# A change to a kernel

A Trainium2 kernel in raw Bass. Each change is traced through the code before it is run; then its result is given, and at the end why.

## The inputs

From the reference program:

~~~python
kernel_name = 'mk_decoder_preln_d1_seqx_r8_5bb291'
~~~

The reference program's inputs, by name, type and shape:

~~~text
x: float32 [8, 256, 128]
ctx_1024: float32 [8, 256, 128]
L0_attn_norm_w: float32 [128]
L0_attn_Wq: float32 [128, 1024]
L0_attn_Wkv: float32 [128, 2048]
L0_attn_Wout: float32 [1024, 128]
L0_attn_Wg: float32 [128, 16]
L0_ffn_Wg: float32 [128, 12]
L0_ffn_Wup: float32 [12, 128, 512]
L0_ffn_bup: float32 [12, 512]
L0_ffn_Wdown: float32 [12, 512, 128]
L0_ffn_bdown: float32 [12, 128]
~~~

## The kernel

This version passes the check below. Parts that the changes do not touch are left out, as marked.

~~~python
from contextlib import ExitStack
import numpy as np
import concourse.bass as bass
from concourse import mybir
F32 = mybir.dt.float32
F32R = mybir.dt.float32r
BF16 = mybir.dt.bfloat16
I32 = mybir.dt.int32
ALU = mybir.AluOpType
ACT = mybir.ActivationFunctionType
AX = mybir.AxisListType
P = 128
B, S, D = 8, 256, 128
T = S // P
NT = B * T
H, DH = 16, 64
PAIRS = H // 2
BLOCKS = 3
RH, RD = 16, 8
HALF = RH * RD * RD // 2
E, HID, TOPK = 12, 512, 3
HC = HID // P
N = B * S
SLOTS = 256
HALVES = SLOTS // P
TILES = (N * TOPK + E * (SLOTS - 1)) // SLOTS
EARLY = -(-((B - 2) * S * TOPK - E * (SLOTS - 1)) // SLOTS)
LATE = TILES - EARLY
DEPTH = 6
ROUNDS = -(-LATE // DEPTH)
CAP = N + SLOTS
PAD = S + SLOTS
ROWS = E * CAP + SLOTS
ROW = D + 2
SKIP = 1 << 20
FOUT = 4
SCALE = DH ** -0.5
NEG = -3.0e38
FOUND = 3.0e38
LN_EPS = 1e-5
RMS_EPS = float(np.finfo(np.float32).eps)
MAGIC = float(0x5F3759DF)
MAX8 = 8
LGW = E + MAX8
def retention_tables():
# ... lines 46 to 53 left out
    sign = np.tile([-1.0, 1.0], half)
# ... lines 55 to 59 left out
    return np.stack(out).reshape(4, T, P, D).transpose(2, 0, 1, 3).astype(np.float32).copy()
def bc(ap, dim, n):
    shape = list(ap.shape)
    return ap.unsqueeze(dim).broadcast_to(shape[:dim] + [n] + shape[dim:])
def decoder(nc, x, ctx, norm_w, wq, wkv, wout, wg, f_wg, f_wup, f_bup, f_wdown, f_bdown, tables, out):
    with ExitStack() as stack:
        def sb(name, shape, dt=F32):
            return stack.enter_context(nc.sbuf_tensor(name, shape, dt))
        def bank(name):
            return stack.enter_context(nc.psum_tensor(name, [P, 512], F32))
        def sem(name):
            return stack.enter_context(nc.semaphore(name))
        x_all = sb("x_all", [P, NT, D])
        wq_sb = sb("wq_sb", [P, H * DH])
        wkv_sb = sb("wkv_sb", [P, 2 * H * DH])
        wout_sb = sb("wout_sb", [P, PAIRS, D])
        wg_sb = sb("wg_sb", [P, H])
# ... lines 77 to 80 left out
        bup_rows = sb("bup_rows", [E * HC, P])
        wqk_hi = sb("wqk_hi", [P, 2, H * DH], F32R)
        wqk_lo = sb("wqk_lo", [P, 2, H * DH], F32R)
        wv_hi = sb("wv_hi", [P, H * DH], F32R)
        wv_lo = sb("wv_lo", [P, H * DH], F32R)
        xT_hi = sb("xT_hi", [P, S], F32R)
        xT_lo = sb("xT_lo", [P, S], F32R)
        xN = sb("xN", [P, S])
        xN_hi = sb("xN_hi", [P, S], F32R)
        xN_lo = sb("xN_lo", [P, S], F32R)
        qk = sb("qk", [P, 2, S])
        ident = sb("ident", [P, P])
        ident16 = sb("ident16", [P, P], BF16)
        mask16 = sb("mask16", [P, 2, P], BF16)
        tri = sb("tri", [P, P])
        ones = sb("ones", [P, P])
        tri_r = sb("tri_r", [P, P], F32R)
        ones_r = sb("ones_r", [P, P], F32R)
        st6 = sb("st6", [P, NT, 6])
        mv = sb("mv", [P, NT, 2])
        rs1 = sb("rs1", [P, NT])
        ms = sb("ms", [P, NT])
        nwt = sb("nwt", [P, NT])
        nwa = sb("nwa", [P, NT])
        nwy = sb("nwy", [P, NT])
        xrn = sb("xrn", [P, T, D])
        gexp = sb("gexp", [P, T, H])
        gate1 = sb("gate1", [P, T, H])
        gate = sb("gate", [P, T, H])
        v_sb = sb("v_sb", [P, T, H, DH])
        nmx = sb("nmx", [P, 2, 2, 2])
        p_sb = sb("p_sb", [P, 2, 2, BLOCKS * P])
        pT = sb("pT", [P, 2, 2, (BLOCKS + 1) * P])
        total = sb("total", [P, 2, T, 2])
        rr = sb("rr", [P, T, 2])
        rg = sb("rg", [P, 2, T, P])
        oT = sb("oT", [P, PAIRS, T, P])
        x1b = sb("x1b", [P, T, D])
        x2b = sb("x2b", [P, T, D])
        bst = sb("bst", [P, T, 6])
        bmv = sb("bmv", [P, T, 2])
        brs = sb("brs", [P, T])
        brs3 = sb("brs3", [P, T])
        xn2 = sb("xn2", [P, T, D])
        xc3 = sb("xc3", [P, T, D])
        xn3 = sb("xn3", [P, T, D])
        xn3T = sb("xn3T", [P, S])
        ctx_b = sb("ctx_b", [P, T, D])
        kq1 = sb("kq1", [P, T, D])
        kq2 = sb("kq2", [P, T, D])
        kt = sb("kt", [P, T, D])
        qt = sb("qt", [P, T, D])
        kv = sb("kv", [P, T, 2, HALF])
# ... lines 134 to 195 left out
        xgT_hi = sb("xgT_hi", [P, 2, SLOTS], F32R)
        xgT_lo = sb("xgT_lo", [P, 2, SLOTS], F32R)
        with nc.sbuf_tensor("kv_hi", [P, T, 2, HALF], F32R) as kv_hi, nc.sbuf_tensor("kv_lo", [P, T, 2, HALF], F32R) as kv_lo:
            pass
        hT = sb("hT", [P, 2, HC, SLOTS])
        y_in = sb("y_in", [P, TOPK * FOUT * D])
        y_sb = sb("y_sb", [P, DEPTH, HALVES, D])
        y3 = [a[:, 0:TOPK * FOUT * D].rearrange("p (k n d) -> p k n d", k=TOPK, n=FOUT) for a in (
            wkv_sb, y_in,
            p_sb[:, :, :, :].rearrange("p a h k -> p (a h k)"), pT[:, :, :, :].rearrange("p a h k -> p (a h k)"))]
        kv_last = wkv_sb[:, :].rearrange("p (t a n) -> p t a n", t=T, a=2)
        spare = sb("spare", [P, 1])
        spare_p = sb("spare_p", [P, 3 + T * TOPK])
        sc = stack.enter_context(nc.psum_tensor("sc", [P, 3, 512], F32))
        zb = bank("zb")
        tb = [bank("tb_a"), bank("tb_b")]
        ob = bank("ob")
        xb = bank("xb")
        ffn_up = [[sc[:, 0, :], sc[:, 2, :]], tb]
        ffn_T = sc[:, 1, :]
        def state_bank(b, half):
            return ob if b == B - 1 and half else xb
        def ffn_out(n):
            return ob if n > 1 and n % 2 == 0 else zb
        FIRST, OTHERS = slice(0, P), slice(P, H * DH)
        LAST_CHAIN = 3
        def score_bank(w, h):
            return 1 if h else 2 * w
        def score_place(w, h):
            return score_bank(w, h) - w
        ld_x, ld_xs, ld_wq, ld_wk, ld_wv, ld_wo, ld_n, ld_g, ld_tab, ld_bd, ld_ctx, stored = (
            sem(n) for n in ("ld_x", "ld_xs", "ld_wq", "ld_wk", "ld_wv", "ld_wo", "ld_n", "ld_g", "ld_tab", "ld_bd", "ld_ctx", "stored"))
        ld_e = [sem(f"ld_e{u}") for u in range(DEPTH)]
        ld_d = [sem(f"ld_d{u}") for u in range(DEPTH)]
        scattered = [sem(f"scattered{u}") for u in range(DEPTH)]
        dispatched, padded, ld_y = sem("dispatched"), sem("padded"), [sem(f"ld_y{c}") for c in range(NT // FOUT)]
        consts = sem("consts")
        consts_v = sem("consts_v")
# ... lines 234 to 239 left out
        v_nm, v_split, v_xlo, v_rg, v_norm, v_V, v_x1, v_x2, v_xn2, v_ret, v_xc3, v_xn3, v_lg, v_dl, v_xrn, v_chain = (
            sem(n) for n in ("v_nm", "v_split", "v_xlo", "v_rg", "v_norm", "v_V", "v_x1", "v_x2", "v_xn2", "v_ret", "v_xc3", "v_xn3",
                             "v_lg", "v_dl", "v_xrn", "v_chain"))
        a_P, a_PA, a_qk, a_hi_wv, a_PT, a_V, a_xT, a_xN, a_ge, a_xn3T, a_el = (
            sem(n) for n in ("a_P", "a_PA", "a_qk", "a_hi_wv", "a_PT", "a_V", "a_xT", "a_xN", "a_ge", "a_xn3T", "a_el"))
        a_kv, v_kv = sem("a_kv"), sem("v_kv")
        p_kv, p_q, p_sum, p_ret, p_pack, p_keep, p_cell, p_chain = (
            sem(n) for n in ("p_kv", "p_q", "p_sum", "p_ret", "p_pack", "p_keep", "p_cell", "p_chain"))
        pe_CNT, v_hit, v_filled, v_slot, v_pad, v_first, v_plan, v_fin = (sem(n) for n in ("pe_CNT", "v_hit", "v_filled", "v_slot", "v_pad", "v_first", "v_plan", "v_fin"))
        f_row = sem("f_row")
        f_T, f_hi, f_w, f_xg, f_up, f_gelu, f_dn, f_y, f_out = (
            sem(n) for n in ("f_T", "f_hi", "f_w", "f_xg", "f_up", "f_gelu", "f_dn", "f_y", "f_out"))
        xs = nc.dram_tensor("tokens_by_expert", (ROWS, ROW), F32, kind="Internal").ap()
        ys = nc.dram_tensor("results_by_token", (TOPK * N, D), F32, kind="Internal").ap()
        def at(b, per, k):
            if isinstance(b, tuple):
                return b[0] * per + (b[1] * per + k)
            return b * per + k
        def wait(eng, s, value):
            if not isinstance(value, int) or value > 0:
                eng.wait_ge(s, value)
        def back(b):
            return (b[0], b[1] - 1) if isinstance(b, tuple) else b - 1
        def after(b):
            return (b[0], b[1] + 1) if isinstance(b, tuple) else b + 1
        def tile_of(b, t):
            return (b[0] * T + (b[1] * T + t)) if isinstance(b, tuple) else b * T + t
        def lagged(cur, prev, s, lag):
            b = cur if s >= lag else prev
            if b is None:
                return None
            return b, (s - lag) % PAIRS
        block = stack.enter_context(nc.Block())
        @block.sync
        def _(sp):
            x_v = x.rearrange("b (t p) d -> p (b t) d", p=P)
            sp.dma_start(x_all[:, 0:T, :], x_v[:, 0:T, :]).then_inc(ld_x, 16)
            sp.dma_start(wkv_sb[:, 0:H * DH], wkv[:, 0:H * DH]).then_inc(ld_wk, 16)
            sp.dma_start(wkv_sb[:, H * DH:], wkv[:, H * DH:]).then_inc(ld_wv, 16)
            sp.dma_start(x_all[:, T:NT, :], x_v[:, T:NT, :]).then_inc(ld_xs, 16)
            sp.dma_start(tab[:, :, :, :], tables).then_inc(ld_tab, 16)
            sp.dma_start(ctx_b[:, :, :], ctx[0].rearrange("(t p) d -> p t d", p=P)).then_inc(ld_ctx, 16)
# ... lines 282 to 286 left out
            with sp.Fori(0, B - 1) as i:
                sp.wait_ge(p_kv, at((i, 1), T, 0))
                sp.dma_start(ctx_b[:, :, :], ctx_v[bass.ds(i + 1, 1)].rearrange("a p t d -> p (a t) d")).then_inc(ld_ctx, 16)
            dn_v = f_wdown.rearrange("e (c p) d -> e p c d", p=P)
# ... lines 291 to 328 left out
            for c in range(NT // FOUT):
                n = slice(c * FOUT, (c + 1) * FOUT)
                sp.wait_ge(f_out, c + 1)
                sp.dma_start(out_v[:, n, :], x_all[:, n, :]).then_inc(stored, 16)
            sp.wait_ge(stored, 16 * (NT // FOUT))
            for u in range(DEPTH):
                sp.wait_ge(scattered[u], len(range(u, TILES, DEPTH)) * HALVES * 16)
        @block.gpsimd
        def _(pool):
# ... lines 338 to 370 left out
            LINKS = 3 + 1 + 3
            BASE = 6
            def rotate(b, link0, src, dst, which):
                c, s = tab[:, 2 * which], tab[:, 2 * which + 1]
                def pairs(a):
                    return a.rearrange("p t (n two) -> p t n two", two=2)
                pool.tensor_tensor(kq1[:, :, :], src[:, :, :], c, ALU.mult).then_inc(p_chain, 1)
                for a, o in ((0, 1), (1, 0)):
                    pool.tensor_tensor(pairs(kq2[:, :, :])[:, :, :, a], pairs(src[:, :, :])[:, :, :, o],
                                       pairs(s)[:, :, :, a], ALU.mult).then_inc(p_chain, 1)
                pool.wait_ge(p_chain, at(b, LINKS, BASE + link0 + 3))
                return pool.tensor_tensor(dst[:, :, :], kq1[:, :, :], kq2[:, :, :], ALU.add)
            def keys(b, at_b, link0):
                pool.wait_ge(ld_ctx, at(b, 16, 16))
                rotate(at_b, link0, ctx_b, kt, 1).then_inc(p_chain, 1)
            def outer(b):
                wait(pool, pe_RET, at(b, 4, 0))
                keys(b, b, 0)
                pool.wait_ge(p_chain, at(b, LINKS, BASE + 4))
                for t in range(T):
                    products(t, kv).then_inc(p_kv, 1)
            def products(t, into):
                k = kt[:, t, :].rearrange("p (h d) -> p h d", h=RH)
                v = ctx_b[:, t, :].rearrange("p (h e) -> p h e", h=RH)
                o = into[:, t, :, :].rearrange("p a (h d e) -> p (a h) d e", d=RD, e=RD)
                return pool.tensor_tensor(o, bc(k, 3, RD), bc(v, 2, RD), ALU.mult)
            def retained(b, t):
                for half in range(2):
                    pool.wait_ge(v_ret, at(b, 4, 2 * t + half + 1))
                    n = 2 * (2 * t + half)
                    q4, q2 = sum4[:, :, :], sum2[:, :, :]
                    pr = prod[:, half, :].rearrange("p (n d) -> p n d", d=RD)
                    pool.tensor_tensor(q4, pr[:, :, 0:4], pr[:, :, 4:8], ALU.add).then_inc(p_sum, 1)
                    pool.wait_ge(p_sum, at(b, 8, n + 1))
                    pool.tensor_tensor(q2, q4[:, :, 0:2], q4[:, :, 2:4], ALU.add).then_inc(p_sum, 1)
                    pool.wait_ge(p_sum, at(b, 8, n + 2))
                    pool.tensor_tensor(ret[:, t, half * 64:(half + 1) * 64], q2[:, :, 0], q2[:, :, 1], ALU.add).then_inc(p_ret, 1)
            def queries(b, link0=4):
                if b == B - 2:
                    pool.wait_ge(p_chain, at(b, LINKS, BASE + link0))
                pool.wait_ge(v_xn2, at(b, 1, 1))
                rotate(b, link0, xn2, qt, 0).then_inc(p_q, 1)
            def carry(n):
                return pool.tensor_tensor(spare_p[:, n:n + 1], tri[:, 0:1], tri[:, 0:1], ALU.mult)
            def pack(b):
                pool.wait_ge(v_xn3, at(b, 1, 1))
                wait(pool, dispatched, at(b, 16 * T * TOPK, 16))
                carry(0)
                for t in range(T):
                    ins = pool.tensor_copy(packed[:, t, :, 0:D], bc(xn3[:, t, :], 1, TOPK))
                ins.then_inc(p_pack, 1)
            def send(b, n):
                t, k = divmod(n, TOPK)
                pool.indirect_dma_start(
                    out=xs, out_offset=bass.IndirectOffsetOnAxis(ap=slot_i[:, t, k:k + 1], axis=0),
                    in_=packed[:, t, k, :], in_offset=None).then_inc(dispatched, 16)
            def begin(b):
                if b == B - 1:
                    pool.wait_ge(padded, E * 16)
                pool.wait_ge(v_slot, at(b, 1, 1))
                pool.wait_ge(p_pack, at(b, 1, 1))
                carry(1)
            def dispatch(b):
                begin(b)
                for n in range(T * TOPK):
                    send(b, n)
            def keep(b):
                pool.wait_ge(v_x2, at(b, 1, 1))
                carry(2)
                pool.tensor_copy(x_all[:, bass.ds(tile_of(b, 0), T), :], x2b[:, :, :]).then_inc(p_keep, 1)
            def first_half(b, cur):
                begin(b)
                send(b, 0)
                pool.wait_ge(v_norm, at(cur, PAIRS, 1))
                carry(4)
                send(b, 1)
                pool.wait_ge(v_nm, at(cur, PAIRS, 4))
                carry(5)
                send(b, 2)
            def batch(b, older):
                queries(b)
                if older is not None:
                    send(older, 3)
                for t in range(T):
                    retained(b, t)
                    if older is not None:
                        send(older, 4 + t)
                keep(b)
                pack(b)
                outer(after(b))
                first_half(b, after(after(b)))
            outer(0)
            batch(0, None)
            with pool.Fori(0, B - 3) as i:
                batch((i, 1), (i, 0))
            keys(B - 1, B - 2, 4)
            queries(B - 2, 8)
            send(B - 3, 3)
            retained(B - 2, 0)
            send(B - 3, 4)
            for t in range(T):
                products(t, kv_last).then_inc(p_kv, 1)
            retained(B - 2, 1)
            send(B - 3, 5)
            keep(B - 2)
            pack(B - 2)
            def scatter(n):
                u = n % DEPTH
                pool.wait_ge(p_cell, n + 1)
                pool.wait_ge(f_y, n + 1)
                carry(3).then_inc(p_cell, 1)
                for a in range(HALVES):
                    pool.indirect_dma_start(
                        out=ys, out_offset=bass.IndirectOffsetOnAxis(ap=row_i[:, u, a:a + 1], axis=0),
                        in_=y_sb[:, u, a, :], in_offset=None,
                        bounds_check=TOPK * N - 1, oob_is_err=False).then_inc(scattered[u], 16)
            begin(B - 2)
            for n in range(3):
                send(B - 2, n)
            queries(B - 1)
            send(B - 2, 3)
            retained(B - 1, 0)
            scatter(0)
            send(B - 2, 4)
# ... lines 495 to 502 left out
        def _(act):
# ... lines 504 to 506 left out
            def high_q(c):
                act.activation(wqk_hi[:, 0, c], wq_sb[:, c], ACT.Copy, scale=SCALE).then_inc(a_wqk, 1)
            def high_k(c):
                act.activation(wqk_hi[:, 1, c], wkv_sb[:, c], ACT.Copy).then_inc(a_wqk, 1)
            def xT_out(b):
                act.wait_ge(pe_XT, at(b, 1, 1))
                act.activation(xN[:, :], zb[:, S:2 * S], ACT.Copy, scale=normw_sb[:, 0:1])
                act.activation(xN_hi[:, :], zb[:, S:2 * S], ACT.Copy, scale=normw_sb[:, 0:1]).then_inc(a_xN, 1)
            def next_x(b):
                act.wait_ge(v_xlo, at(b, 1, 1))
                if b != 0:
                    act.wait_ge(pe_Z, at(back(b), PAIRS, PAIRS))
                act.activation(xT_hi[:, :], xN_hi[:, :], ACT.Copy)
                act.activation(xT_lo[:, :], xN_lo[:, :], ACT.Copy).then_inc(a_xT, 1)
            def qk_out(b, s):
                act.wait_ge(pe_Z, at(b, PAIRS, s + 1))
                act.activation(qk[:, :, :].rearrange("p h j -> p (h j)"), zb[:, :], ACT.Copy).then_inc(a_qk, 1)
            def probs(b, s):
                act.wait_ge(v_nm, at(b, PAIRS, s + 1))
                w = s % 2
                for h in (1, 0):
                    k, n = score_bank(w, h), score_place(w, h)
                    act.activation(p_sb[:, w, h, 0:P], sc[:, k, S:S + P], ACT.Exp, bias=nmx[:, w, 0, n:n + 1],
                                   accum_out=total[:, w, 0, h:h + 1])
                    act.activation(p_sb[:, w, h, P:3 * P], sc[:, k, 0:S], ACT.Exp, bias=nmx[:, w, 1, n:n + 1],
                                   accum_out=total[:, w, 1, h:h + 1]).then_inc(a_PA if h else a_P, 1)
            def pT_out(b, s):
                act.wait_ge(pe_T, at(b, PAIRS, s + 1))
                wait(act, v_norm, at(b, PAIRS, s - 1))
                for h in range(2):
                    ins = act.activation(pT[:, s % 2, h, :], tb[h][:, :], ACT.Copy)
                ins.then_inc(a_PT, 1)
            def v_out(b, n, src, t, half):
                act.wait_ge(pe_V, at(b, 4, n))
                act.activation(v_sb[:, t, half * 8:half * 8 + 8, 0:DH], src[:, :].rearrange("p (h d) -> p h d", h=8), ACT.Copy).then_inc(a_V, 1)
            def kv_high(b, t):
                act.wait_ge(p_kv, at(b, T, t + 1))
                act.activation(kv_hi[:, t, :, :], kv[:, t, :, :], ACT.Copy).then_inc(a_kv, 1)
            def step(cur, prev, nxt, s):
                split = cur is not None and prev is not None and s == 2
                if split:
                    kv_high(prev, 0)
                if cur is not None and s + 1 < PAIRS:
                    qk_out(cur, s + 1)
                    if split:
                        kv_high(prev, 1)
                elif cur is not None and nxt is not None:
                    qk_out(nxt, 0)
                if prev is not None and s == 7:
                    act.wait_ge(pe_XN, at(prev, 1, 1))
                    act.activation(xn3T[:, :], xb[:, 0:S], ACT.Copy).then_inc(a_xn3T, 1)
                if cur is not None:
                    if s == 7 and nxt is not None:
                        next_x(nxt)
                    if s == 0:
                        act.wait_ge(pe_G, at(cur, 1, 1))
                        act.activation(gexp[:, :, :].rearrange("p t h -> p (t h)"), xb[:, 32:32 + T * H], ACT.Exp, scale=-1.0).then_inc(a_ge, 1)
                    probs(cur, s)
                if (w := lagged(cur, prev, s, 1)) and (cur is not None or s < 1):
                    pT_out(*w)
                if s == 3 and nxt is not None:
                    xT_out(nxt)
                if cur is not None:
                    if s == 1:
                        v_out(cur, 2, xb, 0, 0)
                        v_out(cur, 4, tb[1], 1, 0)
                if prev is not None:
                    if s == 7:
                        act.wait_ge(v_dl, at(prev, 1, 1))
                        act.activation(el[:, :, :], dl[:, :, :], ACT.Exp).then_inc(a_el, 1)
# ... lines 577 to 586 left out
            act.wait_ge(ld_wv, 16)
            act.activation(wv_hi[:, :], wkv_sb[:, H * DH:], ACT.Copy).then_inc(a_hi_wv, 1)
            for s in range(PAIRS):
                if s == 4:
# ... lines 591 to 602 left out
            def gelu(n):
                if n == EARLY:
                    act.wait_ge(v_plan, 1)
                table, k = (first_plan, n) if n < EARLY else (plan, n - EARLY)
                x = act.value_load(table[0:1, 1, k:k + 1], min_val=0, max_val=E - 1)
                for j in range(2):
                    act.wait_ge(f_up, 2 * n + j + 1)
                    for m in range(2):
                        c = 2 * j + m
                        ins = act.activation(hT[:, n % 2, c, :], ffn_up[n % 2][j][:, m * SLOTS:(m + 1) * SLOTS],
                                             ACT.Gelu, bias=bup_sb[:, bass.ds(x, 1), c:c + 1].rearrange("p a c -> p (a c)"))
                    ins.then_inc(f_gelu, 1)
            def up_high(n):
                u = n % DEPTH
                act.wait_ge(ld_e[u], (n // DEPTH + 1) * 32)
                act.activation(wup_hi[:, n % 2, :], wup_sb[:, u, :], ACT.Copy).then_inc(f_w, 1)
            def tokens_high(n):
                act.wait_ge(f_T, n + 1)
                act.activation(xgT_hi[:, n % 2, :], ffn_T[:, 0:SLOTS], ACT.Copy).then_inc(f_hi, 1)
            def tile(n):
                if n + 1 < TILES:
                    up_high(n + 1)
                    tokens_high(n + 1)
                gelu(n)
# ... lines 627 to 639 left out
        def _(pe):
            pe.wait_ge(consts, 1)
            def x_T(b):
                pe.wait_ge(v_xrn, at(b, 1, 1))
                for t in range(T):
                    ins = pe.transpose(zb[:, S + t * P:S + (t + 1) * P], xrn[:, t, :], ident[:, :])
                ins.then_inc(pe_XT, 1)
            def split_product(o, lhs, rhs, last):
                for n, (l, m) in enumerate(((0, 0), (0, 1), (1, 0))):
                    ins = pe.matmul(o, lhs[l], rhs[m], start=(n == 0), stop=(last and n == 2), skip_group_check=True)
                return ins
# ... lines 651 to 700 left out
            def weigh(b, s):
                pe.wait_ge(a_PT, at(b, PAIRS, s + 1))
                wait(pe, v_norm, at(b, PAIRS, s))
                if s == 0:
                    pe.wait_ge(v_V, at(b, 2, 2))
                    pe.wait_ge(a_V, at(b, 2, 2))
                for t in range(T):
                    for h in range(2):
                        ins = pe.matmul(ob[h * DH:(h + 1) * DH, t * P:S], v_sb[:, t, 2 * s + h, :],
                                        pT[:, s % 2, h, t * S:(2 + t) * P], start=(t == 0), stop=(t == 1), skip_group_check=True)
                ins.then_inc(pe_PV, 1)
            def expert_biases():
                pe.wait_ge(ld_wo, 48)
                pe.wait_ge(a_V, 1)
                pe.transpose(xb[:, 0:E * HC], bup_rows[:, :], ident[0:E * HC, 0:E * HC]).then_inc(pe_bup, 1)
            def gates(b, older):
                if older is not None:
                    pe.wait_ge(v_lg, at(older, 1, 1))
                else:
                    pe.wait_ge(ld_g, 16)
                for t in range(T):
                    ins = pe.matmul(xb[:, 32 + t * H:32 + (t + 1) * H], xN[:, t * P:(t + 1) * P], wg_sb[:, :], start=True, stop=True)
                ins.then_inc(pe_G, 1)
            def values(b, prev):
# ... lines 725 to 727 left out
                for n, (dst, t, half) in enumerate(plan):
# ... lines 729 to 736 left out
                    c, k = slice(t * P, (t + 1) * P), slice(half * 512, half * 512 + 512)
                    split_product(dst[:, :], (xT_hi[:, c], xT_lo[:, c]), (wv_hi[:, k], wv_lo[:, k]), True).then_inc(pe_V, 1)
            def project(cur, b, pairs):
                pe.wait_ge(a_bup, 1)
                if cur is not None:
                    pe.wait_ge(a_V, at(cur, 2, 1))
                else:
                    pe.wait_ge(v_filled, at(b, 1, 1))
                pe.wait_ge(v_norm, at(b, PAIRS, PAIRS))
                for s in pairs:
                    for t in range(T):
                        ins = pe.matmul(xb[:, t * P:(t + 1) * P], oT[:, s, t, :], wout_sb[:, s, :],
                                        start=(t == 0 and s == 0), stop=(s == PAIRS - 1), skip_group_check=True)
                return ins
            def state(b, t, half):
# ... lines 752 to 759 left out
                if b == B - 1:
                    if n == 0:
                        pe.wait_ge(p_kv, at(b, T, T))
                    if t:
                        pe.matmul(o[:, :], ones[:, :], kv_last[:, 0, half, :], start=True, stop=False)
                    pe.matmul(o[:, :], tri[:, :], kv_last[:, t, half, :], start=(t == 0), stop=True).then_inc(pe_RET, 1)
                    return
                if half == 0:
# ... lines 768 to 772 left out
            def ffn_in(b):
                pe.wait_ge(v_xc3, at(b, 1, 1))
                pe.wait_ge(v_ret, at(b, 4, 4))
                for t in range(T):
                    ins = pe.transpose(xb[:, t * P:(t + 1) * P], xc3[:, t, :], ident[:, :])
                ins.then_inc(pe_XN, 1)
            def logits(b):
                pe.wait_ge(a_xn3T, at(b, 1, 1))
                for t in range(T):
                    ins = pe.matmul(xb[:, t * E:(t + 1) * E], xn3T[:, t * P:(t + 1) * P], fwg_sb[:, :], start=True, stop=True)
                ins.then_inc(pe_LG, 1)
            def counts(cur, b):
                pe.wait_ge(v_hit, at(b, 1, 1))
                if cur is not None:
                    pe.wait_ge(a_ge, at(cur, 1, 1))
                o = [xb[:, 64 + n * E:64 + (n + 1) * E] for n in range(3)]
                pe.matmul(o[0], tri16[:, :], hit16[:, 0, :], start=True, stop=True)
                pe.matmul(o[1], ones16[:, :], hit16[:, 0, :], start=True, stop=False)
                pe.matmul(o[1], tri16[:, :], hit16[:, 1, :], start=False, stop=True)
                pe.matmul(o[2], ones16[:, :], hit16[:, 0, :], start=True, stop=False)
                pe.matmul(o[2], ones16[:, :], hit16[:, 1, :], start=False, stop=True).then_inc(pe_CNT, 1)
            def step(cur, prev, nxt, older, s):
                if cur is not None:
                    scores(cur, s)
                if prev is not None:
                    if s in (4, 5):
                        state(prev, s - 4, 0)
                if cur is not None and s + 1 < PAIRS:
                    qk_of(cur, s + 1, nxt)
                elif cur is not None and nxt is not None:
                    qk_of(nxt, 0, None)
                if cur is not None and s == 0:
                    gates(cur, older)
                if prev is not None and s == 7:
                    ffn_in(prev)
                if (w := lagged(cur, prev, s, 1)) and (cur is not None or s < 1):
                    turn(*w)
                if prev is not None and s == 2:
                    project(cur, prev, range(PAIRS)).then_inc(pe_OUT, 1)
                if prev is not None and s == 7:
                    logits(prev)
                if (w := lagged(cur, prev, s, 2)) and (cur is not None or s < 2):
                    weigh(*w)
                if s == 3 and nxt is not None:
                    pe.wait_ge(a_qk, at(cur, PAIRS, s + 2))
                    x_T(nxt)
                if cur is not None:
                    if s == 1:
                        values(cur, prev)
                if prev is None and s == 3:
                    expert_biases()
                if prev is not None:
                    if s in (4, 5):
                        state(prev, s - 4, 1)
                if older is not None:
                    counts(cur, older)
            def batch(cur, prev, nxt):
                for s in range(1, PAIRS):
                    step(cur, prev, nxt, None, s)
                step(nxt, cur, None, prev, 0)
# ... lines 833 to 840 left out
            def turn_tokens(n):
                u = n % DEPTH
                pe.wait_ge(ld_e[u], (n // DEPTH + 1) * 32)
                wait(pe, f_xg, n)
                for a in range(HALVES):
                    ins = pe.transpose(ffn_T[:, a * P:(a + 1) * P], xg[:, u, a, 0:D], ident[:, :])
                ins.then_inc(f_T, 1)
            def up(n):
                pe.wait_ge(f_xg, n + 1)
                wait(pe, f_gelu, 2 * (n - 1))
                for k in range(HC):
                    c = slice(k * P, (k + 1) * P)
                    ins = split_product(ffn_up[n % 2][k // 2][:, (k % 2) * SLOTS:(k % 2 + 1) * SLOTS],
                                        (wup_hi[:, n % 2, c], wup_lo[:, n % 2, c]),
                                        (xgT_hi[:, n % 2, :], xgT_lo[:, n % 2, :]), True)
                    if k % 2:
                        ins.then_inc(f_up, 1)
# ... lines 858 to 894 left out
                up(n)
                if n > LAST_CHAIN:
                    down(n - 1)
            down(TILES - 1)
        @block.vector
        def _(dve):
            dve.memset(ones[:, :], 1.0).then_inc(consts_v, 1)
            dve.memset(base[:, E:E + 1], float(E * CAP))
            dve.memset(lg[:, :, E:LGW], NEG).then_inc(consts_v, 1)
            dve.memset(pick[:, :, TOPK:MAX8], NEG).then_inc(consts_v, 1)
            dve.memset(ones16[:, :], 1.0).then_inc(consts_v, 1)
            dve.wait_ge(tables_ready, 8)
            dve.tensor_copy(filled[:, :], region[:, :]).then_inc(v_filled, 1)
            def rsqrt(link, out_, val, n):
                y, a, t = nwy[:, 0:n], nwa[:, 0:n], nwt[:, 0:n]
                link(dve.tensor_single_scalar(t.bitcast(I32), val.bitcast(I32), 1, ALU.logical_shift_right))
                link(dve.tensor_scalar(y.bitcast(I32), t.bitcast(I32), -1.0, MAGIC, ALU.mult, ALU.add))
                for k in range(3):
                    link(dve.scalar_tensor_tensor(a, y, -0.5, y, ALU.mult, ALU.mult))
                    link(dve.scalar_tensor_tensor(t, a, 1.0, val, ALU.mult, ALU.mult))
                    link(dve.scalar_tensor_tensor(y if k < 2 else out_, t, 1.5, y, ALU.add, ALU.mult))
            n1 = [0]
            def link1(ins):
                n1[0] += 1
                ins.then_inc(stat1, 1)
                dve.wait_ge(stat1, n1[0])
            def first_stats(a, z):
                for n in range(a, z):
                    ins = dve.bn_stats(st6[:, n, :], x_all[:, n, :])
                return ins
            def first_moments(a, z):
                for n in range(a, z):
                    ins = dve.bn_aggr(mv[:, n, :], st6[:, n, :])
                return ins
            def first_scale(a, z):
                link1(dve.tensor_scalar(ms[:, a:z], mv[:, a:z, 1], 1.0 + RMS_EPS, LN_EPS * RMS_EPS, ALU.mult, ALU.add))
                rsqrt(link1, rs1[:, a:z], ms[:, a:z], z - a)
            dve.wait_ge(ld_x, 16)
            link1(first_stats(0, T))
            link1(first_moments(0, T))
            first_scale(0, T)
            CHAIN = 50
            sent = [0]
            def chain(i=None):
                def link(ins, carry=False):
                    sent[0] += 1
                    ins.then_inc(v_chain, 1)
                    dve.wait_ge(v_chain, sent[0] if i is None else i * CHAIN + sent[0])
                    if carry:
                        dve.memset(spare[:, :], 0.0)
                return link
            def norm_in(b):
                wait(dve, pe_XT, at(b, 1, 0))
                for t in range(T):
                    n = tile_of(b, t)
                    ins = dve.tensor_scalar(xrn[:, t, :], x_all[:, bass.ds(n, 1), :].rearrange("p a d -> p (a d)"),
                                            mv[:, bass.ds(n, 1), 0], rs1[:, bass.ds(n, 1)], ALU.subtract, ALU.mult)
                ins.then_inc(v_xrn, 1)
            def maxima(b, s):
                dve.wait_ge(pe_S, at(b, PAIRS, s + 1))
                w = s % 2
                dve.tensor_reduce(nmx[:, w, 0, :], sc[:, w:w + 2, S:S + P], AX.X, ALU.max, negate=True)
                dve.tensor_reduce(nmx[:, w, 1, :], sc[:, w:w + 2, 0:S], AX.X, ALU.max, negate=True).then_inc(v_nm, 1)
            def x_low(b):
                dve.wait_ge(a_xN, at(b, 1, 1))
                dve.tensor_tensor(xN_lo[:, :], xN[:, :], xN_hi[:, :], ALU.subtract).then_inc(v_xlo, 1)
            def ratio(b, s, link):
                if s == 0:
                    dve.wait_ge(a_ge, at(b, 1, 1))
                    link(dve.tensor_scalar(gate1[:, :, :], gexp[:, :, :], 1.0, None, ALU.add))
                    link(dve.reciprocal(gate[:, :, :], gate1[:, :, :]))
                dve.wait_ge(a_P, at(b, PAIRS, s + 1))
                link(dve.reciprocal(rr[:, :, :], total[:, s % 2, :, :]))
                dve.tensor_tensor(rg[:, s % 2, :, :].rearrange("p t (h d) -> p t h d", h=2), bc(rr[:, :, :], 3, DH),
                                  bc(gate[:, :, 2 * s:2 * s + 2], 3, DH), ALU.mult).then_inc(v_rg, 1)
            def scale_out(b, s):
                dve.wait_ge(pe_PV, at(b, PAIRS, s + 1))
                dve.tensor_tensor(oT[:, s, :, :], ob[:, 0:S].rearrange("p (t i) -> p t i", t=T),
                                  pT[:, s % 2, :, BLOCKS * P:], ALU.mult).then_inc(v_norm, 1)
            def v_out(b, n, src, t, half):
                dve.wait_ge(pe_V, at(b, 4, n))
                dve.tensor_copy(v_sb[:, t, half * 8:half * 8 + 8, 0:DH], src[:, :].rearrange("p (h d) -> p h d", h=8)).then_inc(v_V, 1)
            def centre(link, src, dst):
                for t in range(T):
                    ins = dve.bn_stats(bst[:, t, :], src[:, t, :])
                link(ins, carry=True)
                for t in range(T):
                    ins = dve.bn_aggr(bmv[:, t, :], bst[:, t, :])
                link(ins)
                for t in range(T):
                    ins = dve.tensor_scalar(dst[:, t, :], src[:, t, :], bmv[:, t, 0:1], None, ALU.subtract)
                return ins
            def deviation(link, dst):
                link(dve.tensor_scalar(dst[:, :], bmv[:, :, 1], LN_EPS, None, ALU.add))
                rsqrt(link, dst[:, :], dst[:, :], T)
            def first_residual(b, link):
                dve.wait_ge(pe_OUT, at(b, 1, 1))
                ins = dve.tensor_tensor(x1b[:, :, :], x_all[:, bass.ds(tile_of(b, 0), T), :],
                                        xb[:, 0:S].rearrange("p (t d) -> p t d", t=T), ALU.add)
                ins.then_inc(v_x1, 1)
                dve.wait_ge(v_x1, at(b, 1, 1))
                centre(link, x1b, xn2).then_inc(v_xn2, 1)
            def kv_low(b, t):
                dve.wait_ge(a_kv, at(b, T, t + 1))
                dve.tensor_tensor(kv_lo[:, t, :, :], kv[:, t, :, :], kv_hi[:, t, :, :], ALU.subtract).then_inc(v_kv, 1)
            def read_state(b, t, half):
                n = 2 * t + half
                dve.wait_ge(pe_RET, at(b, 4, n + 1))
                if n == 0:
                    dve.wait_ge(p_q, at(b, 1, 1))
                if n >= 2:
                    dve.wait_ge(p_ret, at(b, 4, n - 1))
                q = qt[:, t, half * 64:(half + 1) * 64].rearrange("p (h d) -> p h d", h=8)
                dve.tensor_tensor(prod[:, half, :].rearrange("p (h e d) -> p h e d", h=8, e=RD),
                                  state_bank(b, half)[:, :].rearrange("p (h d e) -> p h e d", h=8, d=RD),
                                  bc(q, 2, RD), ALU.mult).then_inc(v_ret, 1)
            def add_state(t, half, link):
                link(dve.tensor_reduce(ret[:, t, half * 64:(half + 1) * 64], prod[:, half, :].rearrange("p (n d) -> p n d", d=RD), AX.X, ALU.add))
            def second_residual(b, link):
                dve.wait_ge(p_ret, at(b, 4, 4 if b != B - 1 else 2))
                for t in range(T):
                    ins = dve.scalar_tensor_tensor(x2b[:, t, :], ret[:, t, :], brs[:, t:t + 1], x1b[:, t, :], ALU.mult, ALU.add)
                ins.then_inc(v_x2, 1)
                dve.wait_ge(v_x2, at(b, 1, 1))
                centre(link, x2b, xc3).then_inc(v_xc3, 1)
            def scale_third():
                for t in range(T):
                    ins = dve.tensor_scalar(xn3[:, t, :], xc3[:, t, :], brs3[:, t:t + 1], None, ALU.mult)
                ins.then_inc(v_xn3, 1)
            def route_a(b, link):
                dve.wait_ge(pe_LG, at(b, 1, 1))
                dve.tensor_tensor(lg[:, :, 0:E], xb[:, 0:T * E].rearrange("p (t e) -> p t e", t=T),
                                  bc(brs3[:, :], 2, E), ALU.mult).then_inc(v_lg, 1)
                dve.wait_ge(consts_v, 3)
                dve.wait_ge(v_lg, at(b, 1, 1))
                for t in range(T):
                    ins = dve.max(top[:, t, :], lg[:, t, :])
                link(ins)
                dve.tensor_tensor(dl[:, :, :], lg[:, :, 0:E], bc(top[:, :, 0], 2, E), ALU.subtract).then_inc(v_dl, 1)
            def choose(link):
                link(dve.tensor_copy(pick[:, :, 0:TOPK], top[:, :, 0:TOPK]), carry=True)
                for t in range(T):
                    ins = dve.match_replace(rep[:, t, :], pick[:, t, :], lg[:, t, :], FOUND)
                link(ins)
                dve.tensor_single_scalar(hit16[:, :, :], rep[:, :, 0:E], FOUND, ALU.is_equal).then_inc(v_hit, 1)
                link(dve.tensor_single_scalar(hit[:, :, :], rep[:, :, 0:E], FOUND, ALU.is_equal))
            def route_b(b, link):
                dve.wait_ge(pe_CNT, at(b, 1, 1))
                link(dve.tensor_tensor(place[:, :, :], xb[:, 64:64 + T * E].rearrange("p (t e) -> p t e", t=T),
                                       bc(filled[:, :], 1, T), ALU.add))
                dve.tensor_tensor(slot1[:, :, :], place[:, :, :], hit[:, :, :], ALU.mult)
                dve.tensor_tensor(filled[:, :], filled[:, :], xb[:, 64 + T * E:64 + 3 * E], ALU.add).then_inc(v_filled, 1)
                dve.wait_ge(a_el, at(b, 1, 1))
                link(dve.tensor_tensor(hw[:, :, :], hit[:, :, :], el[:, :, :], ALU.mult))
                link(dve.tensor_reduce(es[:, :], hw[:, :, :], AX.X, ALU.add))
                link(dve.reciprocal(er[:, :], es[:, :]))
                dve.tensor_tensor(cwb[:, :, :], hw[:, :, :], bc(er[:, :], 2, E), ALU.mult)
# ... lines 1052 to 1064 left out
            def step(cur, prev, nxt, older, s, link):
                if (w := lagged(cur, prev, s, 1)) and (s != 2 if cur is not None else s < 1):
                    ratio(*w, link)
                if cur is not None:
                    maxima(cur, s)
                    if s == 4 and nxt is not None:
                        x_low(nxt)
                if older is not None and s == 0:
                    choose(link)
                if cur is None and s == 0:
                    tokens(0)
                if older is not None and s == 1 and cur is not None:
                    route_b(older, link)
                if prev is not None:
                    if s == 2 and cur is not None:
                        for t in range(T):
                            kv_low(prev, t)
                    if s == 3:
                        first_residual(prev, link)
                    if s in (4, 5):
                        read_state(prev, s - 4, 0)
                    if s == 6:
                        second_residual(prev, link)
                    if s == 7:
                        deviation(link, brs3)
                        route_a(prev, link)
                if (cur is not None or prev is not None) and (w := lagged(cur, prev, s, 2)) and (cur is not None or s < 2):
                    scale_out(*w)
                if older is not None and s == 1 and cur is None:
                    route_b(older, link)
                if cur is not None and s == 1:
                    v_out(cur, 1, zb, 1, 1)
                    v_out(cur, 3, tb[0], 0, 1)
                if prev is not None:
                    if s in (4, 5):
                        read_state(prev, s - 4, 1)
                    if s == 4:
                        deviation(link, brs)
                if older is not None and s == 0:
                    scale_third()
                if cur is not None and s == 1:
                    ratio(cur, 1, link)
                if older is not None and s == 1:
                    route_c(older, link)
            def batch(cur, prev, nxt, link):
                for s in range(2, PAIRS):
                    step(cur, prev, nxt, None, s, link)
                    if s == 2 and nxt is not None:
                        norm_in(nxt)
                for s in range(2):
                    step(nxt, cur, None, prev, s, link)
            def low_q(c):
                dve.scalar_tensor_tensor(wqk_lo[:, 0, c], wq_sb[:, c], SCALE, wqk_hi[:, 0, c], ALU.mult, ALU.subtract).then_inc(v_split, 1)
            def low_k(c):
                dve.tensor_tensor(wqk_lo[:, 1, c], wkv_sb[:, c], wqk_hi[:, 1, c], ALU.subtract).then_inc(v_split, 1)
# ... lines 1120 to 1130 left out
            dve.wait_ge(a_hi_wv, 1)
            dve.tensor_tensor(wv_lo[:, :], wkv_sb[:, H * DH:], wv_hi[:, :], ALU.subtract).then_inc(v_split, 1)
            dve.wait_ge(ld_xs, 16)
            n1[0] += 1
            first_stats(T, NT).then_inc(stat1, 1)
            step(0, None, None, None, 1, chain())
            dve.wait_ge(stat1, n1[0])
# ... lines 1138 to 1145 left out
            M = N // SLOTS
            def tile_ends(link, todo):
                link(dve.tensor_tensor(uptot[:, :, :], upto[:, :, :], bc(todo, 1, E), ALU.mult))
                link(dve.tensor_reduce(ends[:, :], uptot[:, :, :], AX.X, ALU.add))
            def tile_rows(link, total, n, table):
                link(dve.tensor_tensor(begun[:, :], total, ends[:, :], ALU.subtract))
                link(dve.scalar_tensor_tensor(base[:, 0:E], begun[:, :], float(SLOTS), region[:, :], ALU.mult, ALU.add))
                link(dve.tensor_tensor(jump[:, :], base[:, 1:E + 1], base[:, 0:E], ALU.subtract))
                link(dve.tensor_tensor(past[:, 0:n, :], bc(ends[:, :], 1, n), bc(tau[:, 0:n], 2, E), ALU.is_le))
                link(dve.tensor_tensor(moved[:, 0:n, :], past[:, 0:n, :], bc(jump[:, :], 1, n), ALU.mult))
                dve.tensor_reduce(eid[:, 0:n], past[:, 0:n, :], AX.X, ALU.add)
                link(dve.tensor_reduce(rows[:, 0:n], moved[:, 0:n, :], AX.X, ALU.add))
                dve.tensor_scalar(table[:, 1, :], eid[:, 0:n], float(E - 1), None, ALU.min)
                link(dve.tensor_tensor(rows[:, 0:n], rows[:, 0:n], tau256[:, 0:n], ALU.add))
                return dve.tensor_scalar(table[:, 0, :], rows[:, 0:n], base[:, 0:1], float(E * CAP), ALU.add, ALU.min)
            def early_plan(part, link):
                if part == 0:
                    link(dve.scalar_tensor_tensor(count[:, :], filled[:, :], float(1 - SLOTS), region[:, :], ALU.add, ALU.subtract))
                    link(dve.tensor_tensor(more[:, :, :], bc(count[:, :], 2, M), bc(steps256[:, :], 1, E), ALU.is_gt))
                    link(dve.tensor_reduce(whole[:, :], more[:, :, :], AX.X, ALU.add))
                if part == 1:
                    tile_ends(link, whole[:, :])
                    link(dve.tensor_tensor(ahead[:, :], ends[:, :], whole[:, :], ALU.subtract))
                    link(dve.tensor_scalar(ahead[:, :], ahead[:, :], -1.0, float(EARLY), ALU.mult, ALU.add))
                    link(dve.scalar_tensor_tensor(used[:, :], ahead[:, :], 0.0, whole[:, :], ALU.max, ALU.min))
                if part == 2:
                    tile_rows(link, whole[:, :], EARLY, first_plan).then_inc(v_first, 1)
            def late_plan(link):
                link(dve.tensor_tensor(count[:, :], filled[:, :], region[:, :], ALU.subtract))
                link(dve.tensor_tensor(more[:, :, :], bc(count[:, :], 2, M), bc(steps256[:, :], 1, E), ALU.is_gt))
                link(dve.tensor_reduce(whole[:, :], more[:, :, :], AX.X, ALU.add))
                link(dve.tensor_tensor(tiles_of[:, :], whole[:, :], used[:, :], ALU.subtract))
                tile_ends(link, tiles_of[:, :])
                tile_rows(link, whole[:, :], LATE, plan).then_inc(v_plan, 1)
            def tiles_held(link):
                link(dve.tensor_scalar(real[:, :], tau[:, :], ends[:, E - 1:E], None, ALU.is_lt))
                link(dve.tensor_reduce(held[:, :], real[:, :].rearrange("p (g u) -> p u g", u=DEPTH), AX.X, ALU.add))
                done = [len(range((EARLY + j) % DEPTH, EARLY, DEPTH)) for j in range(DEPTH)]
                for j, n in enumerate(done):
                    ins = dve.tensor_scalar(landed[:, j:j + 1], held[:, j:j + 1], float(n), float(HALVES * 16), ALU.add, ALU.mult)
                ins.then_inc(v_plan, 1)
            def tokens(n):
                u = n % DEPTH
                dve.wait_ge(f_hi, n + 1)
                dve.tensor_tensor(xgT_lo[:, n % 2, :], ffn_T[:, 0:SLOTS], xgT_hi[:, n % 2, :], ALU.subtract)
                dve.wait_ge(f_w, n + 1)
                dve.tensor_tensor(wup_lo[:, n % 2, :], wup_sb[:, u, :], wup_hi[:, n % 2, :], ALU.subtract).then_inc(f_xg, 1)
                if n >= DEPTH:
                    dve.wait_ge(scattered[u], n // DEPTH * 16 * HALVES)
                dve.tensor_copy(row_i[:, u, :], xg[:, u, :, D].bitcast(I32))
                dve.tensor_copy(weight[:, u, :], xg[:, u, :, D + 1]).then_inc(f_row, 1)
            def results(n):
                u = n % DEPTH
                table, k = (first_plan, n) if n < EARLY else (plan, n - EARLY)
                if n == 0:
                    dve.wait_ge(ld_bd, 16)
                x = dve.value_load(table[0:1, 1, k:k + 1], min_val=0, max_val=E - 1)
                dve.wait_ge(f_dn, n + 1)
                link(dve.tensor_tensor(y_sb[:, u, :, :], ffn_out(n)[:, 0:HALVES * D].rearrange("p (a d) -> p a d", a=HALVES),
                                  bdn_sb[:, bass.ds(x, 1), :].broadcast_to([P, HALVES, D]), ALU.add))
                for a in range(HALVES):
                    ins = dve.tensor_scalar(y_sb[:, u, a, :], y_sb[:, u, a, :], weight[:, u, a:a + 1], None, ALU.mult)
                ins.then_inc(f_y, 1)
            b = B - 1
            link = chain()
            for s in range(2, PAIRS):
                step(b, b - 1, None, None, s, link)
                if s < 5:
                    early_plan(s - 2, link)
            for s in range(2):
                step(None, b, None, b - 1, s, link)
            dve.wait_ge(v_filled, B)
            dve.tensor_copy(pad_row[:, :], filled[:, :]).then_inc(v_pad, 1)
            first_residual(b, link)
            tokens(1)
            deviation(link, brs)
            read_state(b, 0, 0)
            read_state(b, 0, 1)
            tokens(2)
            results(0)
            for half in range(2):
                read_state(b, 1, half)
                dve.wait_ge(v_ret, at(b, 4, half + 3))
                add_state(1, half, link)
            second_residual(b, link)
            tokens(3)
            results(1)
# ... lines 1233 to 1250 left out
            def linkp(ins):
                fin[0] += 1
                ins.then_inc(v_fin, 1)
                dve.wait_ge(v_fin, fin[0])
            dve.wait_ge(p_keep, B)
            for c in range(NT // FOUT):
                dve.wait_ge(ld_y[c], 16 * TOPK)
                n = slice(c * FOUT, (c + 1) * FOUT)
# ... lines 1259 to 1263 left out
_INS = ['x', 'ctx_1024', 'L0_attn_norm_w', 'L0_attn_Wq', 'L0_attn_Wkv', 'L0_attn_Wout', 'L0_attn_Wg', 'L0_ffn_Wg',
        'L0_ffn_Wup', 'L0_ffn_bup', 'L0_ffn_Wdown', 'L0_ffn_bdown']
def kernel(**inputs):
# ... lines 1267 to 1273 left out
    for name, a in arrays.items():
        args.append(nc.dram_tensor(name, a.shape, mybir.dt.from_np(a.dtype), kind="ExternalInput").ap())
    args.append(nc.dram_tensor("out_0", (B, S, D), F32, kind="ExternalOutput").ap())
# ... lines 1277 to 1280 left out
~~~

## The check

Each version is built for the chip and then run in the instruction-level simulator with its race detector on. The run must end, and the outputs must be finite and agree with the reference within bounds. A version can fail by a data race, a semaphore race, a deadlock, NaN or inf, wrong values, a read of memory that it has not written, or a refusal by the build. The simulator fills memory that was never written with NaN and refuses most reads of bytes that still belong to an earlier tile.

## Change 1, to the kernel above

~~~diff
--- before.py
+++ after.py
@@ -99,9 +99,6 @@
         st6 = sb("st6", [P, NT, 6])
         mv = sb("mv", [P, NT, 2])
         rs1 = sb("rs1", [P, NT])
-        ms = sb("ms", [P, NT])
-        nwt = sb("nwt", [P, NT])
-        nwa = sb("nwa", [P, NT])
         nwy = sb("nwy", [P, NT])
         xrn = sb("xrn", [P, T, D])
         gexp = sb("gexp", [P, T, H])
@@ -112,7 +109,6 @@
         p_sb = sb("p_sb", [P, 2, 2, BLOCKS * P])
         pT = sb("pT", [P, 2, 2, (BLOCKS + 1) * P])
         total = sb("total", [P, 2, T, 2])
-        rr = sb("rr", [P, T, 2])
         rg = sb("rg", [P, 2, T, P])
         oT = sb("oT", [P, PAIRS, T, P])
         x1b = sb("x1b", [P, T, D])
@@ -211,6 +207,10 @@
         tb = [bank("tb_a"), bank("tb_b")]
         ob = bank("ob")
         xb = bank("xb")
+        small = sc[:, 1, 3 * P:]
+        ms, nwt, nwa = (small[:, n * NT:(n + 1) * NT] for n in range(3))
+        rr = small[:, 4 * NT:4 * NT + 2 * T].rearrange("p (t h) -> p t h", t=T)
+        var = small[:, 5 * NT:5 * NT + T]
         ffn_up = [[sc[:, 0, :], sc[:, 2, :]], tb]
         ffn_T = sc[:, 1, :]
         def state_bank(b, half):
@@ -468,10 +468,10 @@
             send(B - 3, 3)
             retained(B - 2, 0)
             send(B - 3, 4)
-            for t in range(T):
-                products(t, kv_last).then_inc(p_kv, 1)
+            products(0, kv_last).then_inc(p_kv, 1)
             retained(B - 2, 1)
             send(B - 3, 5)
+            products(1, kv_last).then_inc(p_kv, 1)
             keep(B - 2)
             pack(B - 2)
             def scatter(n):
@@ -910,8 +910,8 @@
                 link(dve.tensor_single_scalar(t.bitcast(I32), val.bitcast(I32), 1, ALU.logical_shift_right))
                 link(dve.tensor_scalar(y.bitcast(I32), t.bitcast(I32), -1.0, MAGIC, ALU.mult, ALU.add))
                 for k in range(3):
-                    link(dve.scalar_tensor_tensor(a, y, -0.5, y, ALU.mult, ALU.mult))
-                    link(dve.scalar_tensor_tensor(t, a, 1.0, val, ALU.mult, ALU.mult))
+                    link(dve.scalar_tensor_tensor(a, val, -0.5, y, ALU.mult, ALU.mult))
+                    link(dve.tensor_tensor(t, a, y, ALU.mult))
                     link(dve.scalar_tensor_tensor(y if k < 2 else out_, t, 1.5, y, ALU.add, ALU.mult))
             n1 = [0]
             def link1(ins):
@@ -964,8 +964,8 @@
                     link(dve.tensor_scalar(gate1[:, :, :], gexp[:, :, :], 1.0, None, ALU.add))
                     link(dve.reciprocal(gate[:, :, :], gate1[:, :, :]))
                 dve.wait_ge(a_P, at(b, PAIRS, s + 1))
-                link(dve.reciprocal(rr[:, :, :], total[:, s % 2, :, :]))
-                dve.tensor_tensor(rg[:, s % 2, :, :].rearrange("p t (h d) -> p t h d", h=2), bc(rr[:, :, :], 3, DH),
+                link(dve.reciprocal(rr, total[:, s % 2, :, :]))
+                dve.tensor_tensor(rg[:, s % 2, :, :].rearrange("p t (h d) -> p t h d", h=2), bc(rr, 3, DH),
                                   bc(gate[:, :, 2 * s:2 * s + 2], 3, DH), ALU.mult).then_inc(v_rg, 1)
             def scale_out(b, s):
                 dve.wait_ge(pe_PV, at(b, PAIRS, s + 1))
@@ -985,8 +985,8 @@
                     ins = dve.tensor_scalar(dst[:, t, :], src[:, t, :], bmv[:, t, 0:1], None, ALU.subtract)
                 return ins
             def deviation(link, dst):
-                link(dve.tensor_scalar(dst[:, :], bmv[:, :, 1], LN_EPS, None, ALU.add))
-                rsqrt(link, dst[:, :], dst[:, :], T)
+                link(dve.tensor_scalar(var, bmv[:, :, 1], LN_EPS, None, ALU.add))
+                rsqrt(link, dst[:, :], var, T)
             def first_residual(b, link):
                 dve.wait_ge(pe_OUT, at(b, 1, 1))
                 ins = dve.tensor_tensor(x1b[:, :, :], x_all[:, bass.ds(tile_of(b, 0), T), :],
@@ -1210,8 +1210,8 @@
             link = chain()
             for s in range(2, PAIRS):
                 step(b, b - 1, None, None, s, link)
-                if s < 5:
-                    early_plan(s - 2, link)
+                if s in (2, 3, 5):
+                    early_plan((2, 3, 5).index(s), link)
             for s in range(2):
                 step(None, b, None, b - 1, s, link)
             dve.wait_ge(v_filled, B)
~~~

### Trace

1. The hunks in order.
   - SBUF tensors `ms`, `nwt`, `nwa` and `rr` are removed.
   - They return as views of `small = sc[:, 1, 3 * P:]`, PSUM bank 1 of `sc`, with a new `var`.
   - Pool: `products(1, kv_last)` moves behind `retained(B - 2, 1)` and `send(B - 3, 5)`; semaphore `p_kv`.
   - `rsqrt`: two operand orders change, and one instruction becomes a `tensor_tensor`.
   - `ratio` uses the PSUM `rr`.
   - `deviation` puts variance plus epsilon in `var` instead of `dst`.
   - `early_plan` parts 0, 1, 2 run at s = 2, 3, 5 instead of 2, 3, 4.

2. Layout. `small` holds columns 384 to 511 of bank 1. With NT = 16, `ms` takes offsets 0-15, `nwt` 16-31, `nwa` 32-47, `rr` 64-67 and `var` 80-81. These are disjoint. The score reads use columns 0:S+P = 0:384, and `ffn_T[:, 0:SLOTS]` uses 0:256. No printed access overlaps in bytes. `rr` rearranges 4 columns to [P, 2, 2], matching `total[:, s % 2, :, :]`.

3. Are the operands legal? The Trainium skill's PSUM page allows VectorE 4-byte writes and at most one PSUM tensor input.
   - `scalar_tensor_tensor(a, val, -0.5, y)` has `val` in PSUM and `y = nwy` in SBUF.
   - `tensor_tensor(t, a, y)` has only `a` in PSUM.
   - `scalar_tensor_tensor(..., t, 1.5, y)` has only `t` in PSUM.
   - `rg` is made from `rr` in PSUM and `gate` in SBUF.
   - The bitcast shift and the magic step each have one tensor input, with 4-byte elements.
   - No instruction takes two PSUM inputs.

4. Arithmetic. The old chain formed a = -0.5·y², t = a·val, y = (t + 1.5)·y. The new chain forms a = -0.5·val·y, t = a·y, which is the same iteration up to rounding. Each result is passed through `link`, which increments and waits, so same-engine reads are ordered. The number of links is unchanged, so `CHAIN = 50` still holds. `var` is written by the first link of `deviation` before the shift reads it, and `dst` is written only by the last link (k = 2).

5. Pool move. For b = 7, `state` waits `p_kv` at 7·2 + 2 = 16 before the first matmul on `kv_last`. Increments 15 and 16 still come from `products(0)` and `products(1)`. Could the later one deadlock? `retained(6, 1)` needs `v_ret` 27 and 28, which come from `read_state(6, 1, ·)`, and that needs `pe_RET` of batch 6. Those states run at PE steps 4 and 5 with `prev` = 6, before any `state(7, ...)`. `kt` and `ctx_b` have no printed writer between the two products: `queries(B - 1)` comes later and writes `qt`, `kq1` and `kq2`. This hunk closes.

6. `early_plan` move. Part 2 needs `whole`, `ends`, `tau`, `tau256` and `region`, and follows parts 0 and 1 in the same chain. It runs after DVE step 5 of the last batch, which needs batch-6 states, scores and probabilities. No printed wait on those paths asks for `v_first`; the consumer of the early table is left out, in the load code. No cycle shows.

7. Bank 1 traffic. `score_bank(w, 1)` is 1 for both w, so every s has head-1 scores in bank 1. ACT reads them in `probs` (`sc[:, k, ...]`, h = 1 first), and PE overwrites them for the next s. The body of `scores` is left out. The skill's PSUM page says two different engines on one bank and quadrant collide even at disjoint columns, and that the guard must be by bank. The new tiles span all 128 partitions, so every quadrant is shared. The question is therefore whether each DVE access to `small` is ordered against PE and ACT in bank 1.

8. Startup. `first_scale(0, T)` uses `ms`, `nwt` and `nwa` before `norm_in` can give PE its input, so batch-0 scores depend on it through `xrn`. The full-width scale for T to NT lies in left-out lines, so nothing is claimed for it.

9. Middle trip, s = 4, with `cur` = b and `prev` = b-1. DVE runs `maxima(b, 4)`, which increments `v_nm` to 8b + 5. ACT's `probs(b, 4)` waits for exactly that value and then reads `sc[:, 1, 256:384]` and `sc[:, 1, 0:256]`. Meanwhile DVE continues to `deviation(link, brs)`, which writes and reads `var`, `nwt` and `nwa` in bank 1. The waits on the DVE path are `a_xN` in `x_low`, `pe_RET` 1 and 2, `p_q`, and `pe_PV` for pair 2. Could any of them imply that `probs(b, 4)` finished? `pe_PV` for pair 2 follows `a_PT` 3, which ACT issues in its step 3, before `probs(b, 4)`. `a_xN` comes from `xT_out`, also step 3. `pe_RET` 2 comes from PE step 4, whose `turn` and `weigh` concern pairs 3 and 2. No `a_PA` or `a_P` wait for s = 4 lies on the printed path. ACT reading and DVE writing the same bank are unordered there.

10. `ratio`, every s. It waits `a_P` at s + 1, meaning both heads' exponentials of s are done, then writes and reads `rr` in bank 1. ACT signals head 1 earlier through `a_PA`, a separate semaphore. Whether `scores(s + 1)` starts on `a_PA` lies in the left-out body. `ratio(s)` runs before `maxima(s + 1)` in DVE order, so nothing on the DVE side makes it wait for those scores to end. `v_rg` is incremented only after the `rr` read.

11. Step 7 and the tail. `deviation(link, brs3)` at s = 7 follows `maxima(cur, 7)`. It also follows `pe_XN`-dependent work only through `route_a`, which comes after it, so the s = 7 exponentials can overlap it. In the tail, `tokens(1)` increments `f_xg` to 2, the value `turn_tokens(2)` waits for before transposing into `ffn_T`, bank 1. DVE goes straight on to `deviation(link, brs)`. The place of that call in the PE program is left out, so this is possible rather than shown.

12. Is the bank guard something this kernel otherwise respects? `counts` writes `xb[:, 64:...]` and waits `a_ge`, whose instruction reads only `xb[:, 32:64]`. Those bytes are disjoint, so that wait guards the bank.

13. Weighing. Arithmetic, operand rules, byte layout, Pool order and plan order all close. What stays open is bank 1 of `sc`, shared by DVE scratch with ACT exponentials and PE scores, with no semaphore between them at s = 4 in every batch that has a predecessor. `ratio` is a likely earlier place. The disjoint bytes mean values would stay right if only byte overlap counted. Since bank conflicts are checked, the forecast is a PSUM bank conflict reported as a data race.

Verdict before the run: it fails with a data race (chance of passing: 22 in 100).

### Result

The version failed with a data race.

~~~text
PsumBankConflict: PSUM bank conflict (core 0): DVE WRITE(sc) and the earlier PE WRITE(sc) both use PSUM bank 1, partitions 0-31, and nothing orders them: the earlier instruction is PE instruction #24 and engine DVE is only synchronized with PE instructions through #22.
Prior Instruction I-3895 :  PE Matmult wait:S[a_PA]>=1 out=[dt.float32@sc_set+640:[[1536, 128], [1, 256]]] in=[dt.bfloat16@mask16_set:[[256, 128], [1, 256]], dt.bfloat16@ident16_set:[[128, 128], [1, 128]]] start_tensor_calc=True stop_tensor_calc=False tile_size=(128, 128) tile_position=(0, 0) 
Current Instruction I-6035 : DVE Reciprocal wait:S[a_P]>=1 out=[dt.float32@sc_set+960:[[1536, 128], [1, 4]]] in=[dt.float32@total_set:[[8, 128], [1, 4]]]  update:S[v_chain]++1
~~~

## Why change 1 failed

Another version passed the same check. Against the failing version (the hunks that bear on the fault; 2 others are left out):

~~~diff
--- before.py
+++ after.py
@@ -99,6 +99,9 @@
         st6 = sb("st6", [P, NT, 6])
         mv = sb("mv", [P, NT, 2])
         rs1 = sb("rs1", [P, NT])
+        ms = sb("ms", [P, NT])
+        nwt = sb("nwt", [P, NT])
+        nwa = sb("nwa", [P, NT])
         nwy = sb("nwy", [P, NT])
         xrn = sb("xrn", [P, T, D])
         gexp = sb("gexp", [P, T, H])
@@ -109,6 +112,7 @@
         p_sb = sb("p_sb", [P, 2, 2, BLOCKS * P])
         pT = sb("pT", [P, 2, 2, (BLOCKS + 1) * P])
         total = sb("total", [P, 2, T, 2])
+        rr = sb("rr", [P, T, 2])
         rg = sb("rg", [P, 2, T, P])
         oT = sb("oT", [P, PAIRS, T, P])
         x1b = sb("x1b", [P, T, D])
@@ -207,10 +211,6 @@
         tb = [bank("tb_a"), bank("tb_b")]
         ob = bank("ob")
         xb = bank("xb")
-        small = sc[:, 1, 3 * P:]
-        ms, nwt, nwa = (small[:, n * NT:(n + 1) * NT] for n in range(3))
-        rr = small[:, 4 * NT:4 * NT + 2 * T].rearrange("p (t h) -> p t h", t=T)
-        var = small[:, 5 * NT:5 * NT + T]
         ffn_up = [[sc[:, 0, :], sc[:, 2, :]], tb]
         ffn_T = sc[:, 1, :]
         def state_bank(b, half):
@@ -964,8 +964,8 @@
                     link(dve.tensor_scalar(gate1[:, :, :], gexp[:, :, :], 1.0, None, ALU.add))
                     link(dve.reciprocal(gate[:, :, :], gate1[:, :, :]))
                 dve.wait_ge(a_P, at(b, PAIRS, s + 1))
-                link(dve.reciprocal(rr, total[:, s % 2, :, :]))
-                dve.tensor_tensor(rg[:, s % 2, :, :].rearrange("p t (h d) -> p t h d", h=2), bc(rr, 3, DH),
+                link(dve.reciprocal(rr[:, :, :], total[:, s % 2, :, :]))
+                dve.tensor_tensor(rg[:, s % 2, :, :].rearrange("p t (h d) -> p t h d", h=2), bc(rr[:, :, :], 3, DH),
                                   bc(gate[:, :, 2 * s:2 * s + 2], 3, DH), ALU.mult).then_inc(v_rg, 1)
             def scale_out(b, s):
                 dve.wait_ge(pe_PV, at(b, PAIRS, s + 1))
@@ -985,8 +985,8 @@
                     ins = dve.tensor_scalar(dst[:, t, :], src[:, t, :], bmv[:, t, 0:1], None, ALU.subtract)
                 return ins
             def deviation(link, dst):
-                link(dve.tensor_scalar(var, bmv[:, :, 1], LN_EPS, None, ALU.add))
-                rsqrt(link, dst[:, :], var, T)
+                link(dve.tensor_scalar(dst[:, :], bmv[:, :, 1], LN_EPS, None, ALU.add))
+                rsqrt(link, dst[:, :], dst[:, :], T)
             def first_residual(b, link):
                 dve.wait_ge(pe_OUT, at(b, 1, 1))
                 ins = dve.tensor_tensor(x1b[:, :, :], x_all[:, bass.ds(tile_of(b, 0), T), :],
~~~

The change moved `rr` from SBUF into `small = sc[:, 1, 3 * P:]`. The message prints its start as 960 = 512 + 448, which is bank 1, column 384 + 64. `score_bank(w, 1)` is also 1, so head 1 of every pair writes its scores there.

The DVE Reciprocal waits `a_P` >= 1, so it is `ratio` for batch 0, pair 0. PE Matmult I-3895 waits only `a_PA` >= 1 and writes from 640 = 512 + 128 with `mask16`; it is likely the opening of head 1's scores for pair 1. `probs` raises `a_PA` before `a_P`, so PE may already be writing bank 1. `a_P` tells DVE that ACT has finished and nothing about PE instruction #24, since DVE is ordered only through #22. The bytes are disjoint, but the bank and partitions 0-31 are shared.

The deciding rule comes from the message and agrees with the Trainium skill's PSUM page: two engines on one bank and quadrant need an order, whatever the columns. Of the five hunks printed, 2, 3 and 4 put `rr` back in SBUF, and 1, 3 and 5 do the same for the other scratch. That is a cure, because DVE scratch leaves the bank.

By that page a chip is at risk too: overlapping accesses raise `PSUM_COLLISION`, and a colliding VectorE write is mostly dropped (not run).

The trace in hindsight. The forecast was right. Step 7 found the shared bank, and step 10 named the reported pair, leaving only the start of `scores(s + 1)` on `a_PA` open because that body is left out. The message settles it.

Step 6 is false in "the consumer of the early table is left out": `gelu` and `results` both read `first_plan` in printed lines; what is not printed is the wait on `v_first`.

Steps 9 and 11 name further conflicts on bank 1, the tail one called possible. No run shows them, and the passing version has none of them, with `nwt`, `nwa` and `dst` in SBUF. The hunks printed touch neither the `early_plan` move nor the `kv_last` products, and two hunks are left out, so they do not settle steps 5 and 6. The recounted 16, 27, 28 and 8b + 5 hold.

To carry over. When scratch moves into spare columns of a PSUM bank, check every engine that uses that bank for an order with the scratch access, including a writer released by an earlier semaphore such as `a_PA`, because disjoint columns do not separate accesses on one bank and quadrant.
